# A change to a kernel

A Trainium2 kernel in raw Bass. Each change is traced through the code before it is run; then its result is given, and at the end why.

## The inputs

From the reference program:

~~~python
kernel_name = 'mk_hybrid_d2_jaxref_r8_5ebb2f'
~~~

The reference program's inputs, by name, type and shape:

~~~text
L0_attn_a_x: float32 [4, 512, 128]
L0_attn_a_w_qkv: float32 [128, 384]
L0_attn_a_b_qkv: float32 [384]
L0_attn_a_w_out: float32 [128, 128]
L0_attn_a_b_out: float32 [128]
L0_attn_a_w1_rpe: float32 [1, 32]
L0_attn_a_b1_rpe: float32 [32]
L0_attn_a_w2_rpe: float32 [32, 16]
L0_attn_a_b2_rpe: float32 [16]
L0_attn_b_Wq: float32 [128, 128]
L0_attn_b_Wk: float32 [128, 128]
L0_attn_b_Wv: float32 [128, 128]
L0_attn_b_Wo: float32 [128, 128]
L0_attn_b_bo: float32 [128]
L0_attn_b_gamma: float32 [128]
L0_attn_b_beta: float32 [128]
L0_ffn_gate_w: float32 [8, 128]
L0_ffn_w1: float32 [8, 128, 512]
L0_ffn_w2: float32 [8, 512, 128]
L1_attn_a_w_in: float32 [128, 512]
L1_attn_a_conv_w: float32 [256, 1, 4]
L1_attn_a_conv_b: float32 [256]
L1_attn_a_w_xproj: float32 [256, 32]
L1_attn_a_w_dt: float32 [256, 256]
L1_attn_a_b_dt: float32 [256]
L1_attn_a_A_log: float32 [256, 16]
L1_attn_a_D: float32 [256]
L1_attn_a_w_out: float32 [256, 128]
L1_attn_a_ln_g: float32 [128]
L1_attn_a_ln_b: float32 [128]
L1_attn_b_Wq: float32 [128, 128]
L1_attn_b_Wk: float32 [128, 128]
L1_attn_b_Wv: float32 [128, 128]
L1_attn_b_Wb: float32 [128, 4]
L1_attn_b_conv_q: float32 [128, 1, 4]
L1_attn_b_conv_k: float32 [128, 1, 4]
L1_attn_b_conv_v: float32 [128, 1, 4]
L1_attn_b_g: float32 [32]
L1_attn_b_Wo: float32 [128, 128]
L1_ffn_gate_weight: float32 [32, 128]
L1_ffn_gate_bias: float32 [32]
L1_ffn_w_gate: float32 [32, 128, 64]
L1_ffn_w_up: float32 [32, 128, 64]
L1_ffn_w_down: float32 [32, 64, 128]
L1_ffn_shared_w_gate: float32 [128, 64]
L1_ffn_shared_w_up: float32 [128, 64]
L1_ffn_shared_w_down: float32 [64, 128]
L1_ffn_anchor_w_gate: float32 [16, 128, 32]
L1_ffn_anchor_w_up: float32 [16, 128, 32]
L1_ffn_anchor_w_down: float32 [16, 32, 128]
~~~

## The kernel

This version passes the check below. Parts that the changes do not touch are left out, as marked.

~~~python
from contextlib import ExitStack
import concourse.bass as bass
from concourse import mybir
F32 = mybir.dt.float32
F32R = mybir.dt.float32r
BF16 = mybir.dt.bfloat16
I32 = mybir.dt.int32
ALU = mybir.AluOpType
ACT = mybir.ActivationFunctionType
AX_X = mybir.AxisListType.X
P = 128
B, T, D = 4, 512, 128
NT = B * T // P
TPB = T // P
# ... lines 15 to 23 left out
        self.ident = self.sb("ident", [P, P])
        self.ident16 = self.sb("ident16", [P, P], BF16)
        self.eps = self.sb("eps", [P, 1])
        self.bank = [ctx.enter_context(nc.psum_tensor(f"bank{i}", [P, 512], F32)) for i in range(8)]
    def sb(self, name, shape, dt=F32, ctx=None):
        return (ctx or self.ctx).enter_context(self.nc.sbuf_tensor(name, shape, dt))
    def sem(self, name):
        s = self.nc.alloc_semaphore(name=name)
        self.own.append(s)
        return s
# ... lines 34 to 38 left out
    def __init__(self, eng, sem, waited=None):
        self.eng, self.sem, self.n, self.base, self.waited = eng, sem, 0, 0, waited
# ... lines 41 to 51 left out
def bcast(ap, *dims):
    return bass.AP(ap.tensor, ap.offset, [ap.ap[0], *dims])
class Norm:
# ... lines 55 to 81 left out
    def normalise(self, dve, link):
# ... lines 83 to 85 left out
        for j in range(NT):
            dve.tensor_scalar(k.xn[:, j, :], k.x[:, j, :], self.mv[:, j, 0:1], self.rstd[:, j:j + 1],
                              ALU.subtract, ALU.mult).then_inc(self.xn_ready, 1)
    def tensor(self, pe, src=None, ready=None):
        k = self.k
        src = k.xn if src is None else src
# ... lines 92 to 97 left out
    def scalar_copy(self, act):
        k = self.k
        for g in range(B):
            act.wait_ge(self.turned, g + 1)
            act.activation(k.xnT[:, g * T:(g + 1) * T], k.bank[g][:], ACT.Copy).then_inc(self.xnT_ready, 1)
def layer_attention(k, tag, w_qkv, b_qkv, w_out, b_out, w1_rpe, b1_rpe, w2_rpe, b2_rpe):
    nc = k.nc
    HID, H = w2_rpe.shape
    HD = D // H
    PARTS = 8
    LIVE = 6 * HD
# ... lines 109 to 114 stand in the diff
    VW = 32
    STEPS = 8
    LAG = 11
    LAST = GROUPS * STEPS
    RING1, RING2, NPT, NSLOT = 3, 3, 8, 3
    PRODUCTS = [(0, 0), (0, 1), (1, 0), (1, 1), (0, 2), (2, 0)]
    with ExitStack() as ctx:
        def sb(name, shape, dt=F32):
            return k.sb(f"{tag}_{name}", shape, dt, ctx)
        def sem(name):
            return k.sem(f"{tag}_{name}")
# ... lines 126 to 130 left out
        w1c = sb("w1c", [HID, 1])
        b1c = sb("b1c", [HID, 1])
# ... lines 133 to 149 stand in the diff
        part = sb("part", [P, 2, 3, NT, D], BF16)
        stack = sb("stack", [P, NSLOT, 2, TPB, GH, PARTS, HD], BF16)
        qkT = sb("qkT", [P, NSLOT, 2, 2, T], BF16)
        qmT = sb("qmT", [P, 2, 2, T], BF16)
# ... lines 154 to 158 left out
        mag = probT[0:HID, 2:4, :].rearrange("p a t -> p (a t)")
        curve = rel[0:H]
# ... lines 161 to 166 stand in the diff
        loaded_bias, loaded_parts = [sem("loaded_bias0"), sem("loaded_bias1")], [sem("loaded_parts0"), sem("loaded_parts1")]
        order, pool_order, act_order = sem("order"), sem("pool_order"), sem("act_order")
        rel_ready, curve_turned, curve_ready, curve_split, curve_stored = (
            sem("rel_ready"), sem("curve_turned"), sem("curve_ready"), sem("curve_split"), sem("curve_stored"))
        turn_ready, ident_ready, reversed_done, xnR_ready = sem("turn_ready"), sem("ident_ready"), sem("reversed"), sem("xnR_ready")
# ... lines 172 to 174 left out
        scored, biased, scored_back, exped = sem("scored"), sem("biased"), sem("scored_back"), sem("exped")
        mixed, mixT_ready, mix_back, o_ready = sem("mixed"), sem("mixT_ready"), sem("mix_back"), sem("o_ready")
        o_turned, oT_ready, projected, added, x_ready = sem("o_turned"), sem("oT_ready"), sem("projected"), sem("added"), sem("x_ready")
        FIRST, END = -STEPS, (GROUPS - 1) * STEPS + 2 * LAG + 1
# ... lines 179 to 192 left out
        def _(sp):
# ... lines 194 to 199 left out
            sp.dma_start(wout[:], w_out).then_inc(loaded_w, 16)
# ... lines 201 to 221 stand in the diff
            link = Link(pool, pool_order)
            pool.iota(rel, [[1, SPAN]], base=1 - T, channel_multiplier=0, allow_small_or_imprecise_dtypes=True).then_inc(rel_ready, 1)
# ... lines 224 to 227 left out
            for slot in range(NSLOT):
# ... lines 229 to 234 left out
            pool.tensor_tensor(k.x[:], k.x[:], bcast(bout[:, 0:1], (0, NT), (1, D)), ALU.add).then_inc(x_ready, 1)
            def split(b):
                tiles = slice(b * TPB, (b + 1) * TPB)
                pool.wait_ge(qkv_ready, (b + 1) * TPB)
                for s in range(2):
                    whole, left = rest[:, 0, :, :], rest[:, 1, :, :]
# ... lines 241 to 248 left out
            for n in range(GROUPS + 1):
                if 0 < n < B:
                    split(n)
                if n < GROUPS:
                    g, b = n // B, n % B
                    tiles, columns = slice(b * TPB, (b + 1) * TPB), slice(g * GH * HD, (g + 1) * GH * HD)
                    if n >= NSLOT:
                        pool.wait_ge(turned, turn_place[n - NSLOT, 1, True] + 1)
                    for s in range(2):
                        for r, pair in enumerate(PRODUCTS):
                            last = pool.tensor_copy(stack[:, n % NSLOT, s, :, :, r, :], part[:, s, pair[s], tiles, columns].rearrange("p j (h d) -> p j h d", d=HD))
                    last.then_inc(stacked, 1)
                if n:
                    g, b = (n - 1) // B, (n - 1) % B
                    tiles, columns = slice(b * TPB, (b + 1) * TPB), slice(g * GH * HD, (g + 1) * GH * HD)
# ... lines 264 to 267 left out
        @block.scalar
# ... lines 269 to 275 stand in the diff
            act.wait_ge(loaded_r, 64)
            link(act.activation(mag, mag, ACT.Relu, bias=b1c[:, 0:1], scale=w1c[:, 0:1]))
            norm.scalar_copy(act)
            for i in range(2):
# ... lines 280 to 286 stand in the diff
                bank = k.bank[7][:].bitcast(BF16)
                if maxima:
                    act.activation(qmT[:, n % 2, hp, :], bank[:, 0:T], ACT.Copy).then_inc(copied, 1)
                else:
                    act.activation(qkT[:, n % NSLOT, hp, :, :].rearrange("p s t -> p (s t)"), bank, ACT.Copy).then_inc(copied, 1)
            def exp(u):
                act.wait_ge(scored_back, u + 1)
                if u >= NPT:
                    act.wait_ge(mixed, (u - NPT) // GH + 1)
                act.activation(probT[:, u % NPT, :], k.bank[3 + u % RING2][:], ACT.Exp).then_inc(exped, 1)
            for step in range(FIRST, END):
# ... lines 298 to 303 left out
                if n is not None:
# ... lines 305 to 307 left out
                    act.activation(mixT[:, n % 2, :], k.bank[6][:], ACT.Copy).then_inc(mixT_ready, 1)
            for g in range(B):
                act.wait_ge(o_turned, g + 1)
                act.activation(oT[:, g * T:(g + 1) * T], k.bank[g][:], ACT.Copy).then_inc(oT_ready, 1)
        @block.vector
        def _(dve):
# ... lines 314 to 320 left out
            dve.tensor_tensor(mag, mag, side, ALU.mult).then_inc(side_ready, 1)
# ... lines 322 to 325 left out
            def split_first_batch():
                dve.wait_ge(qkv_ready, TPB)
                for s in range(2):
                    left = rest[:, s, :, :]
                    for i in range(3):
                        src = qk[:, 0:TPB, s, :] if i == 0 else left
                        last = dve.tensor_copy(part[:, s, i, 0:TPB, :], src)
                        if i < 2:
                            link(last)
                            link(dve.tensor_tensor(left, src, part[:, s, i, 0:TPB, :], ALU.subtract))
# ... lines 336 to 338 left out
            for t in range(NT):
# ... lines 340 to 344 left out
                dve.scalar_tensor_tensor(qk[:, t, 0, :], ps[:, 0:D], SCALE, bqkv[:, 0:D], ALU.mult, ALU.add)
# ... lines 346 to 352 stand in the diff
                n, r, e = u // (2 * STEPS), u // 2 % STEPS, u % 2
                hp, j = r // TPB, r % TPB
# ... lines 355 to 357 left out
                first = bcast(bias[:, n // B % 2, 2 * hp + e, T - P + j * P:T - P + j * P + 1], (-P, TPB), (1, P))
                dve.tensor_tensor_reduce(out=neg[:, u % 2, :].rearrange("p (c i) -> p c i", i=P), in0=k.bank[u % RING1][:].rearrange("p (c i) -> p c i", i=P),
                                         in1=first, scale=-1.0, scalar=3e38, op0=ALU.add, op1=ALU.min,
                                         accum_out=nmax[:, n % 2, hp, j, e:e + 1]).then_inc(biased, 1)
            def lay_maxima(n, hp):
                dve.wait_ge(biased, (2 * n + hp + 1) * STEPS)
                if n or hp:
                    dve.wait_ge(m_ready, 2 * n + hp)
                src, slots = nmax[:, n % 2, hp, :, :], stack[:, n % NSLOT, 0, :, 2 * hp:2 * hp + 2, :, 0]
# ... lines 367 to 369 left out
            for step in range(END):
                n, r = step // STEPS, step % STEPS
                if step < LAST:
                    if r == 0 and n % B == 0:
                        dve.wait_ge(loaded_bias[n // B % 2], 16 * (n // B // 2 + 1))
# ... lines 375 to 381 left out
                if n is not None:
# ... lines 383 to 389 left out
                    dve.tensor_tensor(dst, ov[:, :, :, 0:HD], rsum[:].unsqueeze(3).to_broadcast([P, TPB, GH, HD]), ALU.mult).then_inc(o_ready, 1)
# ... lines 391 to 396 left out
        def _(pe):
            pe.wait_ge(act_order, 1)
            for i in range(2):
                pe.matmul(k.bank[4 + i][0:H, :], w2[:], mag[:, i * T:(i + 1) * T], start=True, stop=True).then_inc(curve_turned, 1)
# ... lines 401 to 408 left out
            for t in range(NT):
# ... lines 410 to 412 left out
                    pe.wait_ge(qkv_ready, t - 3)
# ... lines 414 to 420 stand in the diff
                if maxima:
                    pe.wait_ge(m_ready, 2 * n + hp + 1)
# ... lines 423 to 426 left out
                backs = sum(group_at(at, 2 * LAG) is not None for at in range(step))
# ... lines 428 to 435 left out
            def score(step):
                n, r = step // STEPS, step % STEPS
                hp, j = r // TPB, r % TPB
                if j == 0:
                    pe.wait_ge(copied, turn_place[n, hp, False] + 1)
                for e in range(2):
                    u, rows = 2 * step + e, slice(64 * e, 64 * e + LIVE)
                    if u >= RING1:
                        pe.wait_ge(biased, u - RING1 + 1)
                    pe.matmul(k.bank[u % RING1][:], qkT[rows, n % NSLOT, hp, 0, j * P:(j + 1) * P], qkT[rows, n % NSLOT, hp, 1, :],
                              start=True, stop=True).then_inc(scored, 1)
            def score_back(at):
                n, r = at // STEPS, at % STEPS
                c, hp = r // 2, r % 2
# ... lines 450 to 466 stand in the diff
                    pe.wait_ge(v1_ready, n + 1)
                    if n:
                        pe.wait_ge(mixT_ready, n)
                for h in range(GH):
                    last = pe.matmul(k.bank[6][VW * h:VW * (h + 1), :], v1[:, n % 2, c, h, :], probT[:, (n * 2 * STEPS + GH * c + h) % NPT, :],
                                     start=(c == 0), stop=(c == TPB - 1), tile_position=(0, VW * h))
# ... lines 473 to 503 left out
def layer_moe_experts(k, tag, gate_w, w1, w2):
    nc = k.nc
    E, F = w1.shape[0], w1.shape[2]
# ... lines 507 to 509 left out
    R = B * E
    assert CAP == P and CAP % 8 == 0 and E % 2 == 0 and FT == B
    with ExitStack() as ctx:
        def sb(name, shape, dt=F32):
            return k.sb(f"{tag}_{name}", shape, dt, ctx)
        def sem(name):
            return k.sem(f"{tag}_{name}")
# ... lines 517 to 526 left out
        rows = sb("rows", [R, 2, T])
# ... lines 528 to 545 left out
        loaded_w = [sem("loaded_w0"), sem("loaded_w1")]
# ... lines 547 to 557 left out
        def _(sp):
            sp.dma_start(gw[:], gate_w).then_inc(loaded_gw, 16)
            sp.sem_inc(w_used, 2)
            with sp.Fori(0, E // 2) as i:
                for s in range(2):
                    sp.wait_ge(w_used, i * 2 + s + 1)
                    sp.dma_start(w1s[:, s, :], w1[bass.ds(i * 2 + s, 1), :, :].rearrange("e d f -> d (e f)")).then_inc(loaded_w[s], 16)
# ... lines 565 to 567 left out
        def _(pool):
# ... lines 569 to 573 left out
            for i in range(2):
                pool.wait_ge(part_made, i + 1)
                pool.tensor_tensor(left[:], k.xn[:] if i == 0 else left[:], xpart[:, i, :, :], ALU.subtract).then_inc(part_taken, 1)
            pool.wait_ge(slots_ready, 1)
            with pool.Fori(0, E // 2) as i:
                for s in range(2):
                    pool.wait_ge(pick_used, i * 2 + s + 1)
                    pool.tensor_copy(own[:, s, :], slots[:, bass.ds(i * 2 + s, 1), :].rearrange("p e j -> p (e j)")).then_inc(own_ready, 1)
# ... lines 582 to 743 left out
def layer_linear_attention(k, tag, Wq, Wk, Wv, Wo, bo, gamma, beta):
    nc = k.nc
    with ExitStack() as ctx:
        def sb(name, shape, dt=F32):
            return k.sb(f"{tag}_{name}", shape, dt, ctx)
        def sem(name):
            return k.sem(f"{tag}_{name}")
# ... lines 751 to 773 left out
        loaded_w = sem("loaded_w")
# ... lines 775 to 782 left out
        def _(sp):
            for dst, src in ((wqv[:, 0:D], Wq), (wqv[:, D:2 * D], Wv), (wk[:], Wk), (wo[:], Wo)):
                sp.dma_start(dst, src).then_inc(loaded_w, 16)
            for dst, src in ((bov, bo), (gam, gamma), (bet, beta)):
                sp.dma_start(dst[:], src.partition_broadcast(P)).then_inc(loaded_w, 16)
        @block.gpsimd
        def _(pool):
# ... lines 790 to 792 left out
            pool.tensor_tensor(xb[:], k.xn[:], bcast(bov[:, 0:1], (0, NT), (1, D)), ALU.add).then_inc(pool_order, 1)
            pool.tensor_tensor(k.x[:], k.x[:], bcast(bet[:, 0:1], (0, NT), (1, D)), ALU.add).then_inc(pool_order, 1)
        @block.scalar
        def _(act):
            norm.scalar_sqrt(act)
            norm.scalar_copy(act)
            for t in range(NT):
                act.wait_ge(qmax_ready, t + 1)
                act.wait_ge(v_ready, t + 1)
                act.activation(qe[:, t, :], k.bank[4 + t % 2][:, 0:D], ACT.Exp, bias=nqmax[:, t:t + 1], accum_out=qsum[:, t:t + 1]).then_inc(qe_ready, 1)
            for b in range(B):
                act.wait_ge(kmax_ready, b + 1)
                act.activation(keT[:, b, :], k.bank[6 + b % 2][:], ACT.Exp, bias=nkmax[:, b:b + 1], accum_out=ksum[:, b:b + 1]).then_inc(ke_ready, 1)
            for b in range(B):
                act.wait_ge(q_turned, b + 1)
                act.activation(qeT[:, b, :], k.bank[2 + b % 2][:], ACT.Copy).then_inc(qT_copied, 1)
# ... lines 809 to 896 left out
def layer_scan(k, tag, w_in, conv_w, conv_b, w_xproj, w_dt, b_dt, A_log, Dskip, w_out, ln_g, ln_b):
    nc = k.nc
    DI, N = A_log.shape
    TAPS = conv_w.shape[2]
    C = DI // P
    G2 = 4 // C
# ... lines 903 to 908 stand in the diff
        def sem(name):
            return k.sem(f"{tag}_{name}")
        norm = Norm(k, tag, ctx)
        both = sb("both", [P, 2, NT])
# ... lines 913 to 916 left out
        win = sb("win", [D, 2 * DI])
# ... lines 918 to 924 stand in the diff
        z2 = sb("z2", [P, NT, D])
        xp = sb("xp", [P, C, B, TAPS - 1 + T])
        xc = sb("xc", [P, C, B, T])
# ... lines 928 to 941 stand in the diff
        bc_done, bc_ready, dt_done, dt_ready, soft_ready = sem("bc_done"), sem("bc_ready"), sem("dt_done"), sem("dt_ready"), sem("soft_ready")
        dtx_ready, skip_ready = sem("dtx_ready"), sem("skip_ready")
        bT_done, bT_ready, dtx_turned, diag_ready, pushed = sem("bT_done"), sem("bT_ready"), sem("dtx_turned"), sem("diag_ready"), sem("pushed")
# ... lines 945 to 954 stand in the diff
            sp.dma_start(win[:], w_in).then_inc(loaded_w, 16)
            sp.dma_start(cw[:], conv_w.rearrange("(c p) a k -> p c (a k)", p=P)).then_inc(loaded_w, 16)
# ... lines 957 to 964 stand in the diff
            sp.dma_start(lngb[:, 1:2], ln_b.rearrange("(d a) -> d a", a=1)).then_inc(loaded_w, 16)
        @block.gpsimd
        def _(pool):
# ... lines 968 to 995 stand in the diff
                act.wait_ge(norm.turned, g + 1)
                act.activation(k.xnT[:, g * T:(g + 1) * T], k.bank[g][:], ACT.Identity, bias=lngb[:, 1:2], scale=lngb[:, 0:1])\
                   .then_inc(norm.xnT_ready, 1)
            def silu(b):
                for c in range(C):
                    act.wait_ge(conv_ready, b * C + c + 1)
                    act.activation(xc[:, c, b, :], xc[:, c, b, :], ACT.Silu).then_inc(xc_ready, 1)
            act.wait_ge(pool_order, 1)
            for b in range(B):
                for m in range(2 * C):
# ... lines 1006 to 1008 left out
                    if m < C:
                        act.activation(xp[:, m, b, TAPS - 1:], bank[:], ACT.Copy).then_inc(xz_copied, 1)
# ... lines 1011 to 1013 left out
                    silu(b - 1)
# ... lines 1015 to 1021 stand in the diff
                    link(act.activation(dtx[:, c, b, :], k.bank[i % 4][:], ACT.Abs, bias=cols[:, 1, c:c + 1]))
                    act.activation(dtx[:, c, b, :], dtx[:, c, b, :], ACT.Exp, scale=-1.0).then_inc(dt_ready, 1)
            act.wait_ge(dt_ready, C * B)
            for c in range(C):
                act.activation(dtx[:, c, :, :], dtx[:, c, :, :], ACT.Ln, bias=1.0).then_inc(soft_ready, 1)
# ... lines 1027 to 1046 stand in the diff
            for t in range(NT):
                last = dve.bn_stats(norm.stats[:, t, :], k.x[:, t, :])
# ... lines 1049 to 1056 left out
            for t in range(NT):
                dve.tensor_scalar(z2[:, t, :], k.x[:, t, :], norm.mv[:, t, 0:1], both_rstd[:, 1, t:t + 1],
                                  ALU.subtract, ALU.mult).then_inc(z2_ready, 1)
            dve.tensor_scalar(grow[:], both_rstd[:, 0, :], 1.0, None, ALU.add)
            dve.scalar_tensor_tensor(shift[:], norm.mv[:, :, 0], -1.0, both_rstd[:, 0, :], ALU.mult, ALU.mult).then_inc(shift_ready, 1)
            dve.wait_ge(loaded_w, 16 * (NW + 1))
            dve.wait_ge(pool_order, 1)
            for b in range(B):
                for c in range(C):
                    dve.wait_ge(xz_copied, b * 2 * C + c + 1)
                    link(dve.tensor_scalar(xc[:, c, b, :], xp[:, c, b, 0:T], cw[:, c, 0:1], cols[:, 0, c:c + 1], ALU.mult, ALU.add))
                    for j in range(1, TAPS):
                        last = dve.scalar_tensor_tensor(xc[:, c, b, :], xp[:, c, b, j:j + T], cw[:, c, j:j + 1], xc[:, c, b, :], ALU.mult, ALU.add)
                        if j < TAPS - 1:
# ... lines 1071 to 1084 stand in the diff
                link(dve.tensor_tensor(dt_[:, c, :, :], dt_[:, c, :, :], dtx[:, c, :, :], ALU.add))
                dve.tensor_tensor(dtx[:, c, :, :], dt_[:, c, :, :], xc[:, c, :, :], ALU.mult).then_inc(dtx_ready, 1)
            dve.wait_ge(bT_done, 1)
            dve.wait_ge(dtx_ready, C)
            for c in range(C):
                dve.tensor_scalar(xc[:, c, :, :], xc[:, c, :, :], cols[:, 2, c:c + 1], None, ALU.mult).then_inc(skip_ready, 1)
            for b in range(B):
                dve.wait_ge(dtx_turned, b * C + 2)
                dve.tensor_copy(dtxT[:, b * TPB:(b + 1) * TPB, 1, :], k.bank[b * C + 1][:].rearrange("p (j d) -> p j d", d=P)).then_inc(dtxT_ready[1], 1)
            def scan(q):
                i = q % UN
                dve.wait_ge(keep_ready, q + 1)
                dve.wait_ge(pushed, q + 1)
                if q >= UN:
# ... lines 1099 to 1110 stand in the diff
                    c, b = i % C, g * G2 + i // C
                    dve.tensor_tensor(zs[:, c, b, :], zs[:, c, b, :], k.bank[i][:], ALU.mult).then_inc(gated, 1)
            for q in range(UNITS):
                scan(q)
                if q % Q == GATE_AT and q > Q:
                    gate(q // Q - 1)
                if q:
                    weigh(q - 1)
            weigh(UNITS - 1)
            gate(B // G2 - 1)
# ... lines 1121 to 1126 left out
        def _(pe):
            norm.tensor(pe, z2, z2_ready)
            pe.wait_ge(loaded_w, 16 * (NW + 1))
# ... lines 1130 to 1135 left out
                    pe.matmul(k.bank[4 + i % 4][:], win[:, m * P:(m + 1) * P], k.xnT[:, b * T:(b + 1) * T], start=True, stop=True).then_inc(xz_done, 1)
            pe.wait_ge(xz_copied, 2 * C * B)
# ... lines 1138 to 1144 stand in the diff
                    if i >= 4:
                        pe.wait_ge(gated, i - 3)
# ... lines 1147 to 1157 stand in the diff
            pe.wait_ge(bT_ready, 1)
            for b in range(B):
                for c in range(C):
# ... lines 1161 to 1195 stand in the diff
                for i in range(UN):
# ... lines 1197 to 1211 stand in the diff
            pe.wait_ge(gated, C * B + C * B)
# ... lines 1213 to 1218 left out
def layer_moe_tokens(k, tag, gate_weight, gate_bias, w_gate, w_up, w_down, s_gate, s_up, s_down, a_gate, a_up, a_down):
    nc = k.nc
    E, I = w_gate.shape[0], w_gate.shape[2]
# ... lines 1222 to 1225 left out
    ET, AT = E * I // P, L * AI // P
# ... lines 1227 to 1232 left out
    RING, LAG = 3, 2
    U = B * TILES
    with ExitStack() as ctx:
        def sb(name, shape, dt=F32):
            return k.sb(f"{tag}_{name}", shape, dt, ctx)
        def sem(name):
            return k.sem(f"{tag}_{name}")
# ... lines 1240 to 1255 left out
        sc, cw, rest = (k.xnT[:, i * T:(i + 1) * T].rearrange("p (j e) -> p j e", e=E) for i in range(3))
        masked, low, work, work1 = (k.xn[:, i * TPB:(i + 1) * TPB, :].rearrange("p a (b e) -> p (a b) e", e=E) for i in range(4))
# ... lines 1258 to 1274 left out
        spread = sb("spread", [P, (ET + AT) * P], BF16)
# ... lines 1276 to 1283 left out
        loaded_gw, loaded_early, loaded_in, loaded_w = sem("loaded_gw"), sem("loaded_early"), sem("loaded_in"), sem("loaded_w")
# ... lines 1285 to 1295 left out
        NE, NI, NW = 4, 2, 3
# ... lines 1297 to 1400 left out
        def _(dve):
# ... lines 1402 to 1468 left out
            def add_acc(c):
                dve.wait_ge(acc_turned, c + 1)
                xc = k.x[:, c * TPB:(c + 1) * TPB, :].rearrange("p j d -> p (j d)")
# ... lines 1472 to 1571 left out
def layer_delta(k, tag, Wq, Wk, Wv, Wb, conv_q, conv_k, conv_v, g, Wo):
    nc = k.nc
    H = Wb.shape[1]
# ... lines 1575 to 1579 left out
    with ExitStack() as ctx:
        def sb(name, shape, dt=F32):
            return k.sb(f"{tag}_{name}", shape, dt, ctx)
        def sem(name):
            return k.sem(f"{tag}_{name}")
# ... lines 1585 to 1620 left out
        loaded_w = sem("loaded_w")
# ... lines 1622 to 1633 left out
        NW = 5 + 3 + H
# ... lines 1635 to 1818 left out
        def _(pe):
# ... lines 1820 to 1849 left out
            for n in range(2 * B):
# ... lines 1851 to 1854 left out
                for j in range(TPB):
                    src = (kb[:, b, j * P:(j + 1) * P], s3[:, 2, b, j * P:(j + 1) * P])[i]
# ... lines 1857 to 1929 left out
def build(nc, a, out):
    with ExitStack() as ctx:
        k = Core(nc, ctx)
        x_loaded, made = k.sem("x_loaded"), k.sem("made")
        with nc.Block() as block:
            @block.sync
            def _(sp):
                sp.dma_start(k.x[:], a["L0_attn_a_x"].rearrange("b (j p) d -> p (b j) d", p=P)).then_inc(x_loaded, 16)
                sp.wait_ge(x_loaded, 16)
            @block.gpsimd
            def _(pool):
                link = Link(pool, made)
                link(pool.memset(k.eps[:], LN_EPS))
                pool.memset(k.ident16[:], 0.0)
                link(pool.memset(k.ident[:], 0.0))
                for m in (k.ident, k.ident16):
                    pool.affine_select(out=m[:], in_=m[:], compare_op=ALU.not_equal, fill=1.0,
                                       base=0, pattern=[[-1, P]], channel_multiplier=1)
        l0a = [a[f"L0_attn_a_{n}"] for n in ("w_qkv", "b_qkv", "w_out", "b_out", "w1_rpe", "b1_rpe", "w2_rpe", "b2_rpe")]
        l0f = [a[f"L0_ffn_{n}"] for n in ("gate_w", "w1", "w2")]
        l0b = [a[f"L0_attn_b_{n}"] for n in ("Wq", "Wk", "Wv", "Wo", "bo", "gamma", "beta")]
        l1a = [a[f"L1_attn_a_{n}"] for n in ("w_in", "conv_w", "conv_b", "w_xproj", "w_dt", "b_dt", "A_log", "D", "w_out",
                                             "ln_g", "ln_b")]
        l1b = [a[f"L1_attn_b_{n}"] for n in ("Wq", "Wk", "Wv", "Wb", "conv_q", "conv_k", "conv_v", "g", "Wo")]
        l1f = [a[f"L1_ffn_{n}"] for n in ("gate_weight", "gate_bias", "w_gate", "w_up", "w_down", "shared_w_gate", "shared_w_up",
                                          "shared_w_down", "anchor_w_gate", "anchor_w_up", "anchor_w_down")]
        layers = [("la", layer_attention, l0a), ("lb", layer_moe_experts, l0f), ("lc", layer_linear_attention, l0b),
                  ("ld", layer_moe_experts, l0f), ("le", layer_scan, l1a), ("lf", layer_moe_tokens, l1f),
                  ("lg", layer_delta, l1b), ("lh", layer_moe_tokens, l1f)]
        for n in PHASES:
            tag, layer, args = layers[n]
            k.next_layer()
            layer(k, tag, *args)
        k.next_layer()
        stored = k.sem("stored")
        with nc.Block() as block:
            @block.sync
            def _(sp):
                sp.dma_start(out.rearrange("b (j p) d -> p (b j) d", p=P), k.x[:]).then_inc(stored, 16)
                sp.wait_ge(stored, 16)
# ... lines 1970 to 1993 left out
~~~

## The check

Each version is built for the chip and then run in the instruction-level simulator with its race detector on. The run must end, and the outputs must be finite and agree with the reference within bounds. A version can fail by a data race, a semaphore race, a deadlock, NaN or inf, wrong values, a read of memory that it has not written, or a refusal by the build. The simulator fills memory that was never written with NaN and refuses most reads of bytes that still belong to an earlier tile.

## Change 1, to the kernel above

~~~diff
--- before.py
+++ after.py
@@ -109,6 +109,8 @@
     SCALE = float(HD) ** -0.5
     SPAN = 2 * T
     WIDE = 2 * T - P
+    CG = 32
+    LONG = 2 * T - CG
     GH = 4
     NG = H // GH
     GROUPS = NG * B
@@ -133,17 +135,14 @@
         w2 = sb("w2", [HID, H])
         b2c = sb("b2c", [H, 1])
         turn = sb("turn", [P, P])
-        ident_r = sb("ident_r", [P, P], F32R)
+        spread = sb("spread", [3 * CG, CG], BF16)
         scratch = nc.dram_tensor(f"{tag}_scratch", [H, SPAN], F32)
-        scratch_high = nc.dram_tensor(f"{tag}_scratch_high", [H, SPAN], F32)
-        scratch_low = nc.dram_tensor(f"{tag}_scratch_low", [H, SPAN], F32)
+        scratch_parts = nc.dram_tensor(f"{tag}_scratch_parts", [3, H, SPAN], BF16)
         table = sb("table", [P, 2, NT * 2 * D])
         bias = table[:, :, 0:GH * WIDE].rearrange("p s (h w) -> p s h w", w=WIDE)
         qk = table[:, 1, :].rearrange("p (t s d) -> p t s d", s=2, d=D)
-        bias_high = sb("bias_high", [P, 2, GH, WIDE], F32R)
-        bias_low = sb("bias_low", [P, 2, GH, WIDE], F32R)
-        curve_high = bias_high[0:H, 1, :, :].rearrange("p h w -> p (h w)")[:, 0:SPAN]
-        curve_low = bias_low[0:H, 1, :, :].rearrange("p h w -> p (h w)")[:, 0:SPAN]
+        bias_parts = sb("bias_parts", [3 * CG, 2, GH, LONG], BF16)
+        curve_parts = bias_parts[0:H, 1, :, :].rearrange("p h w -> p (h w)")[:, 0:3 * SPAN].rearrange("p (i s) -> p i s", s=SPAN)
         v = k.xn
         v1 = sb("v1", [P, 2, TPB, GH, VW])
         rest = sb("rest", [P, 2, TPB, D])
@@ -161,6 +160,7 @@
         xnR = probT[:, 4:8, :].rearrange("p a t -> p (a t)")
         mixT = sb("mixT", [P, 2, T])
         side = mixT[0:HID, :, :].rearrange("p a t -> p (a t)")
+        curve_left = side[0:H]
         rsum = sb("rsum", [P, TPB, GH])
         o, oT = k.xn, k.xnT
         loaded_w, loaded_r = sem("loaded_w"), sem("loaded_r")
@@ -201,21 +201,21 @@
             sp.dma_start(bout[:], b_out.partition_broadcast(P)).then_inc(loaded_w, 16)
             sp.wait_ge(curve_ready, 2)
             sp.dma_start(scratch[:, :], curve).then_inc(curve_stored, 16)
-            sp.wait_ge(curve_split, 2)
-            sp.dma_start(scratch_high[:, :], curve_high.bitcast(F32)).then_inc(curve_stored, 16)
-            sp.dma_start(scratch_low[:, :], curve_low.bitcast(F32)).then_inc(curve_stored, 16)
-            sp.wait_ge(curve_stored, 48)
+            sp.wait_ge(curve_split, 4)
+            sp.dma_start(scratch_parts.rearrange("i h s -> h i s"), curve_parts).then_inc(curve_stored, 16)
+            sp.wait_ge(curve_stored, 32)
             for g in range(NG):
                 if g == 1:
                     sp.wait_ge(parts_made, 2 + B - 1)
                 if g >= 2:
                     sp.wait_ge(biased, (g - 1) * B * 2 * STEPS)
-                src = [bass.AP(d, g * GH * SPAN, [[1, P], [SPAN, GH], [1, WIDE]]) for d in (scratch, scratch_high, scratch_low)]
-                sp.dma_start(bias[:, g % 2, :, :], src[0]).then_inc(loaded_bias[g % 2], 16)
+                whole = bass.AP(scratch, g * GH * SPAN, [[1, P], [SPAN, GH], [1, WIDE]])
+                sp.dma_start(bias[:, g % 2, :, :], whole).then_inc(loaded_bias[g % 2], 16)
                 if g >= 2:
                     sp.wait_ge(scored_back, (g - 1) * B * 2 * STEPS)
-                sp.dma_start(bias_high[:, g % 2, :, :].bitcast(F32), src[1]).then_inc(loaded_parts[g % 2], 16)
-                sp.dma_start(bias_low[:, g % 2, :, :].bitcast(F32), src[2]).then_inc(loaded_parts[g % 2], 16)
+                for i in range(3):
+                    part_i = bass.AP(scratch_parts, (i * H + g * GH) * SPAN, [[1, CG], [SPAN, GH], [1, LONG]])
+                    sp.dma_start(bias_parts[i * CG:(i + 1) * CG, g % 2, :, :], part_i).then_inc(loaded_parts[g % 2], 16)
         @block.gpsimd
         def _(pool):
             k.clear_past()
@@ -269,7 +269,9 @@
         def _(act):
             link = Link(act, act_order)
             norm.scalar_sqrt(act)
-            act.activation(ident_r[:], k.ident[:], ACT.Copy).then_inc(ident_ready, 1)
+            for i in range(3):
+                at = slice(i * CG, (i + 1) * CG)
+                act.activation(spread[at, :], k.ident16[at, at], ACT.Copy).then_inc(ident_ready, 1)
             act.wait_ge(side_ready, 1)
             act.activation(mag, mag, ACT.Ln, bias=1.0).then_inc(logd, 1)
             act.wait_ge(side_ready, 2)
@@ -280,7 +282,9 @@
                 act.wait_ge(curve_turned, i + 1)
                 act.activation(curve[:, i * T:(i + 1) * T], k.bank[4 + i][0:H, :], ACT.Identity, bias=b2c[:, 0:1]).then_inc(curve_ready, 1)
             act.wait_ge(curve_ready, 2)
-            act.activation(curve_high, curve, ACT.Copy).then_inc(curve_split, 1)
+            act.activation(curve_parts[:, 0, :], curve, ACT.Copy).then_inc(curve_split, 1)
+            act.wait_ge(curve_split, 2)
+            act.activation(curve_parts[:, 1, :], curve_left, ACT.Copy).then_inc(curve_split, 1)
             def copy_turn(step):
                 n, hp, maxima = turn_at[step]
                 act.wait_ge(turned, turn_place[turn_at[step]] + 1)
@@ -346,7 +350,10 @@
                 dve.tensor_tensor(qk[:, t, 1, :], ps[:, D:2 * D], bqkv[:, D:2 * D], ALU.add).then_inc(qkv_ready, 1)
                 if t == 0:
                     dve.wait_ge(curve_split, 1)
-                    dve.tensor_tensor(curve_low, curve, curve_high.bitcast(F32), ALU.subtract).then_inc(curve_split, 1)
+                    dve.tensor_tensor(curve_left, curve, curve_parts[:, 0, :], ALU.subtract).then_inc(curve_split, 1)
+                if t == 2:
+                    dve.wait_ge(curve_split, 3)
+                    dve.tensor_tensor(curve_parts[:, 2, :], curve_left, curve_parts[:, 1, :], ALU.subtract).then_inc(curve_split, 1)
                 if t == TPB - 1:
                     split_first_batch()
             def reduce_max(u):
@@ -414,7 +421,7 @@
                 pe.matmul(k.bank[4 + t % 4][:, 0:D], k.xnT[:, t * P:(t + 1) * P], wqkv[:, 0:D], start=True, stop=True)
                 pe.matmul(k.bank[4 + t % 4][:, D:3 * D], xnR[:, t * P:(t + 1) * P], wqkv[:, D:3 * D], start=True, stop=True).then_inc(qkv_done, 1)
             pe.wait_ge(qkv_ready, NT)
-            pe.wait_ge(ident_ready, 1)
+            pe.wait_ge(ident_ready, 3)
             def turn_parts(step):
                 n, hp, maxima = turn_at[step]
                 place = turn_place[turn_at[step]]
@@ -450,17 +457,19 @@
                 if r < 2:
                     pe.wait_ge(copied, turn_place[n, hp, True] + 1)
                 if r == 0 and n % B == 0:
-                    pe.wait_ge(loaded_parts[n // B % 2], 32 * (n // B // 2 + 1))
+                    pe.wait_ge(loaded_parts[n // B % 2], 48 * (n // B // 2 + 1))
                 for e in range(2):
                     u, rows = 2 * at + e, slice(64 * e, 64 * (e + 1))
                     if u >= RING2:
                         pe.wait_ge(exped, u - RING2 + 1)
-                    pe.matmul(k.bank[3 + u % RING2][:], qkT[rows, n % NSLOT, hp, 1, c * P:(c + 1) * P], qmT[rows, n % 2, hp, :], start=True, stop=False)
+                    pe.matmul(k.bank[3 + u % RING2][:], qkT[rows, n % NSLOT, hp, 1, c * P:(c + 1) * P], qmT[rows, n % 2, hp, :], start=True, stop=True)
                 for e in range(2):
                     u, w0 = 2 * at + e, T - P - c * P
-                    pe.matmul(k.bank[3 + u % RING2][:], ident_r[:], bias_high[:, n // B % 2, 2 * hp + e, w0:w0 + T], start=False, stop=False)
-                    pe.matmul(k.bank[3 + u % RING2][:], ident_r[:], bias_low[:, n // B % 2, 2 * hp + e, w0:w0 + T], start=False, stop=True)\
-                        .then_inc(scored_back, 1)
+                    for i in range(P // CG):
+                        w = w0 + i * CG
+                        last = pe.matmul(k.bank[3 + u % RING2][i * CG:(i + 1) * CG, :], spread[:], bias_parts[:, n // B % 2, 2 * hp + e, w:w + T],
+                                         start=False, stop=True, skip_group_check=True, tile_position=(0, i * CG))
+                    last.then_inc(scored_back, 1)
             def mix(n, c):
                 pe.wait_ge(exped, n * 2 * STEPS + GH * (c + 1))
                 if c == 0:
@@ -903,6 +912,11 @@
     UN = G2 * C
     Q = N * UN
     UNITS = (B // G2) * Q
+    NW = 12
+    LAG, GATE_AT, PAIRS, DIAGS = 3, 3, 3, 4
+    def unit(q):
+        g, k2, v = q // Q, q % Q // (2 * UN), q % (2 * UN)
+        return g, v // (2 * C), v // 2 % C, 2 * k2 + v % 2
     with ExitStack() as ctx:
         def sb(name, shape, dt=F32):
             return k.sb(f"{tag}_{name}", shape, dt, ctx)
@@ -918,7 +932,7 @@
         cw = sb("cw", [P, C, TAPS])
         cols = sb("cols", [P, 3, C])
         lngb = sb("lngb", [D, 2])
-        wx2 = sb("wx2", [P, C, 2, 2 * N])
+        wx3 = sb("wx3", [P, C, 3, 2 * N])
         wdt = sb("wdt", [P, C, DI])
         wout = sb("wout", [P, C, D])
         A = sb("A", [P, C, N])
@@ -928,14 +942,17 @@
         zs = sb("zs", [P, C, B, T])
         dt_ = sb("dt", [P, C, B, T])
         dtx = sb("dtx", [P, C, B, T])
-        bc = sb("bc", [2 * 2 * N, B, T], F32R)
-        spread = sb("spread", [2 * 2 * N, N, P], F32R)
+        bc = sb("bc", [3 * 2 * N, B, T], BF16)
+        rest = sb("rest", [3 * 2 * N, 2, T])
+        mid = sb("mid", [3 * 2 * N, 2, T], BF16)
+        rows_b = sb("rows_b", [2 * N, B, T])
+        spread = sb("spread", [3 * 2 * N, N, P], BF16)
         keep = sb("keep", [P, B, T])
         bT = sb("bT", [P, NT, N])
         dtxT = sb("dtxT", [P, NT, C, P])
-        diag = sb("diag", [P, 2, G2 * TPB, P])
+        diag = sb("diag", [P, DIAGS, TPB, P])
         h = sb("h", [P, B, T])
-        hc = sb("hc", [P, 2, UN, T])
+        hc = sb("hc", [P, PAIRS, 2, T])
         loaded_w = sem("loaded_w")
         order, pool_order, act_order = sem("order"), sem("pool_order"), sem("act_order")
         z2_ready, xz_done, xz_copied, conv_ready, xc_ready = sem("z2_ready"), sem("xz_done"), sem("xz_copied"), sem("conv_ready"), sem("xc_ready")
@@ -945,10 +962,9 @@
         dtxT_ready = [sem("dtxT_by_act"), sem("dtxT_by_dve")]
         c_done, keep_ready = sem("c_done"), sem("keep_ready")
         spread_ready, shift_ready, bc_high, paired = sem("spread_ready"), sem("shift_ready"), sem("bc_high"), sem("paired")
+        rows_ready, rest_ready, mid_ready = sem("rows_ready"), sem("rest_ready"), sem("mid_ready")
         scanned, hc_ready, summed, gated = sem("scanned"), sem("hc_ready"), sem("summed"), sem("gated")
         out_done, added, x_ready = sem("out_done"), sem("added"), sem("x_ready")
-        NW = 11
-        LAG, GATE_AT = 3, 5
         block = ctx.enter_context(nc.Block())
         @block.sync
         def _(sp):
@@ -957,8 +973,8 @@
             for i, v in enumerate((conv_b, b_dt, Dskip)):
                 sp.dma_start(cols[:, i, :], v.rearrange("(c p) -> p c", p=P), allow_slow_non_contiguous=True).then_inc(loaded_w, 16)
             sp.dma_start(A[:], A_log.rearrange("(c p) n -> p c n", p=P)).then_inc(loaded_w, 16)
-            for r in range(2):
-                sp.dma_start(wx2[:, :, r, :], w_xproj.rearrange("(c p) n -> p c n", p=P)).then_inc(loaded_w, 16)
+            for r in range(3):
+                sp.dma_start(wx3[:, :, r, :], w_xproj.rearrange("(c p) n -> p c n", p=P)).then_inc(loaded_w, 16)
             sp.dma_start(wdt[:], w_dt.rearrange("(c p) n -> p c n", p=P)).then_inc(loaded_w, 16)
             sp.dma_start(wout[:], w_out.rearrange("(c p) n -> p c n", p=P)).then_inc(loaded_w, 16)
             sp.dma_start(lngb[:, 0:1], ln_g.rearrange("(d a) -> d a", a=1)).then_inc(loaded_w, 16)
@@ -968,28 +984,33 @@
             k.clear_past()
             link = Link(pool, pool_order)
             link(pool.memset(xp[:, :, :, 0:TAPS - 1], 0.0))
-            def pair_up(r):
-                for i in range(UN):
-                    pool.wait_ge(hc_ready, (2 * r + 1) * UN + i + 1)
-                    pool.tensor_tensor(hc[:, 0, i, :], hc[:, 0, i, :], hc[:, 1, i, :], ALU.add).then_inc(paired, 1)
+            def pair_up(p):
+                pool.wait_ge(hc_ready, 2 * p + 2)
+                pool.tensor_tensor(hc[:, p % PAIRS, 0, :], hc[:, p % PAIRS, 0, :], hc[:, p % PAIRS, 1, :], ALU.add).then_inc(paired, 1)
+            def build(d):
+                g, bb, _, n = unit(d // 2 * 2 * C + d % 2)
+                if d >= DIAGS:
+                    pool.wait_ge(pushed, (d // 2 - 1) * 2 * C)
+                b = g * G2 + bb
+                column = bT[:, b * TPB:(b + 1) * TPB, n].unsqueeze(2).to_broadcast([P, TPB, P])
+                pool.tensor_tensor(diag[:, d % DIAGS, :, :], bcast(k.ident[:, 0:1], (0, TPB), (1, P)), column, ALU.mult).then_inc(diag_ready, 1)
             pool.wait_ge(bT_ready, 1)
-            for m in range(UNITS // UN):
-                g, n = m // N, m % N
-                if m >= 2:
-                    pool.wait_ge(pushed, (m - 1) * UN)
-                column = bT[:, g * G2 * TPB:(g + 1) * G2 * TPB, n].unsqueeze(2).to_broadcast([P, G2 * TPB, P])
-                pool.tensor_tensor(diag[:, m % 2, :, :], bcast(k.ident[:, 0:1], (0, G2 * TPB), (1, P)), column, ALU.mult).then_inc(diag_ready, 1)
-                if m >= 3 and m % 2:
-                    pair_up((m - 3) // 2)
-            pair_up(UNITS // UN // 2 - 1)
+            for d in range(DIAGS):
+                build(d)
+            for blk in range(UNITS // (2 * C)):
+                pair_up(2 * blk)
+                for d in (2 * blk + DIAGS, 2 * blk + DIAGS + 1):
+                    if d < UNITS // C:
+                        build(d)
+                pair_up(2 * blk + 1)
         @block.scalar
         def _(act):
             link = Link(act, act_order)
             act.wait_ge(norm.var_ready, 1)
             act.activation(both_std[:], both[:], ACT.Sqrt).then_inc(norm.std_ready, 1)
-            for i in range(2):
+            for i in range(3):
                 rows = slice(2 * N * i, 2 * N * (i + 1))
-                act.activation(spread[rows, :, :], k.ident[rows, 2 * N * i + N:2 * N * (i + 1)].unsqueeze(2).to_broadcast([2 * N, N, P]), ACT.Copy)\
+                act.activation(spread[rows, :, :], k.ident16[rows, 2 * N * i + N:2 * N * (i + 1)].unsqueeze(2).to_broadcast([2 * N, N, P]), ACT.Copy)\
                    .then_inc(spread_ready, 1)
             act.wait_ge(loaded_w, 16 * (NW + 1))
             for g in range(B):
@@ -1015,7 +1036,11 @@
             silu(B - 1)
             for b in range(B):
                 act.wait_ge(bc_done, b + 1)
-                act.activation(bc[:, b, :], k.bank[4 + b][0:4 * N, :], ACT.Copy).then_inc(bc_high, 1)
+                act.activation(rows_b[:, b, :], k.bank[4 + b][0:2 * N, :], ACT.Copy).then_inc(rows_ready, 1)
+                act.activation(bc[:, b, :], k.bank[4 + b][0:6 * N, :], ACT.Copy).then_inc(bc_high, 1)
+                act.wait_ge(rest_ready, b + 1)
+                act.activation(bc[2 * N:4 * N, b, :], rest[2 * N:4 * N, b % 2, :], ACT.Copy)
+                act.activation(mid[4 * N:6 * N, b % 2, :], rest[4 * N:6 * N, b % 2, :], ACT.Copy).then_inc(mid_ready, 1)
                 for c in range(C):
                     i = b * C + c
                     act.wait_ge(dt_done, i + 1)
@@ -1027,20 +1052,20 @@
             link(act.activation(A[:].rearrange("p c n -> p (c n)"), A[:].rearrange("p c n -> p (c n)"), ACT.Exp))
             link(act.activation(A[:].rearrange("p c n -> p (c n)"), A[:].rearrange("p c n -> p (c n)"), ACT.Copy, scale=-1.0))
             act.wait_ge(bT_done, 1)
-            act.activation(bT[:].rearrange("p t n -> p (t n)"), k.bank[4][:, 0:NT * N], ACT.Copy).then_inc(bT_ready, 1)
+            act.activation(bT[:], k.bank[4][:].rearrange("p (t n) -> p t n", n=2 * N)[:, :, 0:N], ACT.Copy).then_inc(bT_ready, 1)
             for b in range(B):
                 act.wait_ge(dtx_turned, b * C + 1)
                 act.activation(dtxT[:, b * TPB:(b + 1) * TPB, 0, :], k.bank[b * C][:].rearrange("p (j d) -> p j d", d=P), ACT.Copy)\
                    .then_inc(dtxT_ready[0], 1)
             act.wait_ge(shift_ready, 1)
             for q in range(UNITS):
-                g, n, i = q // Q, q % Q // UN, q % UN
+                g, bb, c, n = unit(q)
                 if UN <= q < UN + NT:
                     t = q - UN
                     act.activation(k.x[:, t, :], k.x[:, t, :], ACT.Identity, bias=shift[:, t:t + 1], scale=grow[:, t:t + 1]).then_inc(x_ready, 1)
                 if q >= UN:
                     act.wait_ge(scanned, q - UN + 1)
-                act.activation(keep[:, i, :], dt_[:, i % C, g * G2 + i // C, :], ACT.Exp, scale=A[:, i % C, n:n + 1]).then_inc(keep_ready, 1)
+                act.activation(keep[:, q % UN, :], dt_[:, c, g * G2 + bb, :], ACT.Exp, scale=A[:, c, n:n + 1]).then_inc(keep_ready, 1)
         @block.vector
         def _(dve):
             link = Link(dve, order)
@@ -1071,14 +1096,15 @@
                             link(last)
                     last.then_inc(conv_ready, 1)
             for b in range(B):
-                low = slice(2 * N, 4 * N)
                 dve.wait_ge(bc_high, b + 1)
-                dve.tensor_tensor(bc[low, b, :], k.bank[4 + b][low, :], bc[low, b, :].bitcast(F32), ALU.subtract).then_inc(bc_ready, 1)
+                dve.tensor_tensor(rest[:, b % 2, :], k.bank[4 + b][0:6 * N, :], bc[:, b, :], ALU.subtract).then_inc(rest_ready, 1)
                 for c in range(C):
                     i = b * C + c
                     dve.wait_ge(dt_done, i + 1)
                     dve.wait_ge(dt_ready, i + 1)
                     dve.tensor_scalar(dt_[:, c, b, :], k.bank[i % 4][:], cols[:, 1, c:c + 1], 0.0, ALU.add, ALU.max).then_inc(gated, 1)
+                dve.wait_ge(mid_ready, b + 1)
+                dve.tensor_tensor(bc[4 * N:6 * N, b, :], rest[4 * N:6 * N, b % 2, :], mid[4 * N:6 * N, b % 2, :], ALU.subtract).then_inc(bc_ready, 1)
             dve.wait_ge(gated, C * B)
             for c in range(C):
                 dve.wait_ge(soft_ready, c + 1)
@@ -1099,12 +1125,13 @@
                     dve.wait_ge(hc_ready, q - UN + 1)
                 dve.tensor_tensor_scan(h[:, i, :], keep[:, i, :], k.bank[4 + q % 2][:], 0.0, ALU.mult, ALU.add).then_inc(scanned, 1)
             def weigh(q):
-                m, i = q // UN, q % UN
+                _, _, _, n = unit(q)
+                p = q // 2
                 dve.wait_ge(scanned, q + 1)
-                dve.wait_ge(c_done, q // C + 1)
-                if m >= 2:
-                    dve.wait_ge(paired if m % 2 else summed, (m // 2 - 1) * UN + i + 1)
-                dve.tensor_tensor(hc[:, m % 2, i, :], h[:, i, :], k.bank[6 + i // C][:], ALU.mult).then_inc(hc_ready, 1)
+                dve.wait_ge(c_done, q // (2 * C) * 2 + n % 2 + 1)
+                if p >= PAIRS:
+                    dve.wait_ge(paired if n % 2 else summed, p - PAIRS + 1)
+                dve.tensor_tensor(hc[:, p % PAIRS, n % 2, :], h[:, q % UN, :], k.bank[6 + n % 2][:], ALU.mult).then_inc(hc_ready, 1)
             def gate(g):
                 dve.wait_ge(summed, (g + 1) * Q // 2)
                 for i in range(UN):
@@ -1138,7 +1165,7 @@
             for b in range(B):
                 pe.wait_ge(xc_ready, (b + 1) * C)
                 for c in range(C):
-                    last = pe.matmul(k.bank[4 + b][0:2 * 2 * N, :], wx2[:, c, :, :].rearrange("p r n -> p (r n)"), xc[:, c, b, :], start=(c == 0), stop=(c == C - 1))
+                    last = pe.matmul(k.bank[4 + b][0:3 * 2 * N, :], wx3[:, c, :, :].rearrange("p r n -> p (r n)"), xc[:, c, b, :], start=(c == 0), stop=(c == C - 1))
                 last.then_inc(bc_done, 1)
                 for m in range(C):
                     i = b * C + m
@@ -1147,11 +1174,11 @@
                     for c in range(C):
                         last = pe.matmul(k.bank[i % 4][:], wdt[:, c, m * P:(m + 1) * P], xc[:, c, b, :], start=(c == 0), stop=(c == C - 1))
                     last.then_inc(dt_done, 1)
-            pe.wait_ge(bc_ready, B)
+            pe.wait_ge(rows_ready, B)
+            pe.wait_ge(rest_ready, B)
             for t in range(NT):
                 b, j = t // TPB, t % TPB
-                for c in range(C):
-                    last = pe.matmul(k.bank[4][:, t * N:(t + 1) * N], xc[:, c, b, j * P:(j + 1) * P], wx2[:, c, 0, 0:N], start=(c == 0), stop=(c == C - 1))
+                last = pe.transpose(k.bank[4][:, t * 2 * N:(t + 1) * 2 * N], rows_b[:, b, j * P:(j + 1) * P], k.ident[0:2 * N, 0:2 * N])
             last.then_inc(bT_done, 1)
             pe.wait_ge(gated, C * B)
             pe.wait_ge(dtx_ready, C)
@@ -1161,35 +1188,33 @@
                     for j in range(TPB):
                         last = pe.transpose(k.bank[b * C + c][:, j * P:(j + 1) * P], dtx[:, c, b, j * P:(j + 1) * P], k.ident[:])
                     last.then_inc(dtx_turned, 1)
-            pe.wait_ge(spread_ready, 2)
+            pe.wait_ge(spread_ready, 3)
+            pe.wait_ge(bc_ready, B)
             pe.wait_ge(skip_ready, C)
             for ready in dtxT_ready:
                 pe.wait_ge(ready, B)
             def push(q):
-                g, i = q // Q, q % UN
-                if i == 0:
-                    pe.wait_ge(diag_ready, q // UN + 1)
+                g, bb, c, n = unit(q)
+                d = q // (2 * C) * 2 + n % 2
+                pe.wait_ge(diag_ready, d + 1)
                 if q >= 2:
                     pe.wait_ge(scanned, q - 1)
                 for j in range(TPB):
-                    t = (g * G2 + i // C) * TPB + j
-                    last = pe.matmul(k.bank[4 + q % 2][:, j * P:(j + 1) * P], dtxT[:, t, i % C, :], diag[:, q // UN % 2, i // C * TPB + j, :],
+                    last = pe.matmul(k.bank[4 + q % 2][:, j * P:(j + 1) * P], dtxT[:, (g * G2 + bb) * TPB + j, c, :], diag[:, d % DIAGS, j, :],
                                      start=True, stop=True)
                 last.then_inc(pushed, 1)
-            def spread_c(r):
-                m, bb = r // G2, r % G2
-                g, n = m // N, m % N
-                if r >= G2:
-                    pe.wait_ge(hc_ready, (r - G2 + 1) * C)
-                pe.matmul(k.bank[6 + bb][:], spread[:, n, :], bc[:, g * G2 + bb, :], start=True, stop=True).then_inc(c_done, 1)
-            def accumulate(r):
-                i = r % UN
-                pe.wait_ge(paired, r + 1)
-                pe.matmul(k.bank[i][:], k.ident[:], hc[:, 0, i, :], start=False, stop=False, skip_group_check=True).then_inc(summed, 1)
+            def spread_c(d):
+                g, bb, _, n = unit(d // 2 * 2 * C + d % 2)
+                if d >= 2:
+                    pe.wait_ge(hc_ready, (d // 2 - 1) * 2 * C + 2 * C - 2 + n % 2 + 1)
+                pe.matmul(k.bank[6 + n % 2][:], spread[:, n, :], bc[:, g * G2 + bb, :], start=True, stop=True).then_inc(c_done, 1)
+            def accumulate(p):
+                pe.wait_ge(paired, p + 1)
+                pe.matmul(k.bank[p % UN][:], k.ident[:], hc[:, p % PAIRS, 0, :], start=False, stop=False, skip_group_check=True).then_inc(summed, 1)
             def accumulate_at(step):
                 q = step - LAG
-                if q >= 0 and q // UN % 2:
-                    accumulate(q // UN // 2 * UN + q % UN)
+                if q >= 0 and q % 2:
+                    accumulate(q // 2)
             def open_sums(g):
                 if g:
                     pe.wait_ge(gated, C * B + g * UN)
@@ -1197,15 +1222,15 @@
                     pe.matmul(k.bank[i][:], k.ident[:], xc[:, i % C, g * G2 + i // C, :], start=True, stop=False, skip_group_check=True)
             push(0)
             push(1)
-            for r in range(G2):
-                spread_c(r)
+            for d in range(2):
+                spread_c(d)
             for q in range(UNITS):
                 if q + 2 < UNITS:
                     push(q + 2)
                 if q == 0 or q % Q == GATE_AT + 1 and q > Q:
                     open_sums(q // Q)
-                if q % C == C - 1 and q // C + G2 < UNITS // C:
-                    spread_c(q // C + G2)
+                if q >= 2 * C and q % (2 * C) < 2:
+                    spread_c(q // (2 * C) * 2 + q % (2 * C))
                 accumulate_at(q)
             for step in range(UNITS, UNITS + LAG):
                 accumulate_at(step)
~~~

### Trace

1. Inventory.
 - Attention constants: `CG = 32`, `LONG = 2T-32 = 992`.
 - Attention buffers: `ident_r`, `bias_high` and `bias_low` go. BF16 `spread` [96,32], `bias_parts` [96,2,GH,992], `scratch_parts` and `curve_parts` (slot 1) come. `curve_left` aliases `side`, inside `mixT`.
 - SP: `curve_split` 4, `curve_stored` 32, three loads per group on `loaded_parts`.
 - ACT/DVE: `curve_split` becomes a four-link chain. `ident_ready` becomes 3.
 - PE `score_back`: four column-tile matmuls per bank, wait 48.
 - Scan: `NW` 12, `unit(q)` reorders units, three-part `bc`, new `rest`, `mid`, `rows_b`, `DIAGS` 4, `PAIRS` 3.

2. Shapes. `LIVE = 6*HD` rows at stride 64 and `PARTS = 8` suggest HD=8, H=16, GH=4, NG=4, GROUPS=16. `curve_parts` takes 3*1024=3072 elements of a 4*992=3968 row, so it fits. The largest element in `part_i` (i=2, g=3) is (32+12)*1024+31+3072+991 = 49150, below 49152. In bounds.

3. Is the split chain ordered? ACT writes part 0 (1). DVE waits 1 and writes `curve_left` (2). ACT waits 2 and writes part 1 (3). DVE at t=2 waits 3 and writes part 2 (4). SP waits 4. Each value has one possible producer, so no semaphore race arises.
 Could ACT's wait for 2 stall DVE's t=0? That needs `qkv_done` from PE, which needs `xnT`. `norm.scalar_copy(act)` stands before the wait, as do both `curve_ready` increments. PE at t>=4 waits `qkv_ready` t-3, and t=5 needs 2, which DVE gives before its t=2 wait for 3. No cycle.

4. Does `curve_left` clobber live `side`? The last printed reader is `dve.tensor_tensor(mag, mag, side, ALU.mult)`, and the curve itself comes from `mag` through PE, so that read is over. The next writer is `mixT` by ACT. It follows `mixed`, then `exped`, then `scored_back`, then `loaded_parts`, issued by SP after `curve_split` 4. Closed. Lines 314-320 and 322-325 are left out. `curve = rel[0:H]` already needs enough partitions.

5. Is slot 1 overwritten before its store? The g=1 loads follow `sp.wait_ge(curve_stored, 32)`, where exactly two DMAs of 16 add up to 32, so both have fully landed. Slot counts: g=0 gives 48 and g=2 gives 96, matched by `48 * (n // B // 2 + 1)`. The g=2 load waits `scored_back` 1*4*16=64, all of group 0's uses. The three DMAs share a semaphore, but only their full total is waited on.

6. Bias arithmetic. `bias_parts[i*32+r, ., w]` is part i of curve[w+r]. `spread[i*32+r, c]` is 1 at r=c, so K=96 sums the three parts at row r. Output row 32i+r needs curve[32i+r+w0+t], and w=w0+32i gives that. The last trip has w=384+96=480, w+512=992=LONG. Both operands are BF16 and the output is fp32 in one bank. Three bf16 parts carry about 24 mantissa bits.

7. Accumulate or overwrite? The first matmul is start=True over 128 partitions and 512 columns of bank 3+u%3. By the Trainium skill's PSUM page its write sets the bits on all four quadrants, and `last_mm` changes nothing, so the four start=False matmuls add. Their outputs start at partitions 0/32/64/96 with `tile_position=(0, i*CG)`, the column match demanded. Different column tiles may share a bank. Can the row tiles collide? The product of e=1 uses rows 64-127 and the bias uses rows 0-95. They share rows 64-95, so they are not disjoint row tiles. e=0 overlaps too. `last.then_inc` on the last tile is sound, as matmuls complete in program order.

8. Scan shapes. `bank[b*C+1]` for b=3 forces C=2; the rearrange of 512 columns by 2N into NT=16 forces N=16. Then G2=2, UN=4, Q=64, UNITS=128. DMAs: win 1, cw 1, cols 3, A 1, wx3 3, wdt 1, wout 1, lngb 2 = 13 = NW+1.
 Space growth is rows_b 8192 + rest 4096 + mid 2048 + wx 256 - spread 4096 - bc 4096 - hc 4096 = 2304 bytes. The printed scan and core buffers come to roughly 199 KB against about 213 KB (208 KiB). Left-out allocations prevent an exact total.

9. `bc` build. ACT writes `rows_b[0:32]` and `bc[0:96]`, then `bc_high`. DVE writes `rest = psum - bc`. ACT, after `rest_ready`, overwrites `bc[32:64]` and writes `mid[64:96]`. DVE, after `mid_ready`, writes `bc[64:96] = rest - mid`. The rows hold high, middle and low. Partition starts are 0, 32, 64, and each DVE pair starts in one quadrant.
 Is `rest` slot 0 reused too soon at b=2? DVE passed `mid_ready` 1 at the end of b=0, after ACT's two reads. `mid` slot 0 at b=2: ACT waits `rest_ready` 3, issued after DVE's b=0 subtraction on a FIFO engine. Same-engine RAW on `rest` is covered by `mid_ready`.
 Deadlock? DVE waits `dt_ready`, which ACT gives after `mid_ready`; ACT's `rest_ready` comes from DVE's first instruction. PE at i=4 needs `gated` 1. It runs.

10. Bank 4 reuse. Transposes wait `rows_ready` 4 and `rest_ready` 4; the latter follows `bc_high`, so all readers are done. Input [32,128], identity [32,32], output [128,32] fp32; 16*32=512 columns. ACT takes `[:, :, 0:N]`, the B columns, and C rows 16..31 are picked by `ident16[rows, 32i+16:32i+32]`. PE waits `bT_ready` before `dtx` reuses bank 4. `spread_c` is behind `bc_ready` 4, which covers ACT's middle write through `mid_ready`.

11. `unit(q)`: q=0,1 give (bb0,c0,n0),(n1); q=5 gives bb1,c0,n1; q=8 gives n=2; q=127 gives g1,bb1,c1,n15. Bank p%4 equals 2*bb+c, matching `open_sums`. `build(d)` for d=3 calls unit(5): bb1,n1, and push(5),push(7) use d=3. `build(4)` waits `pushed` 4, just past the users of d=0 (q=0,2). Correct, also for d=63: 120.

12. `weigh`: q=6 has p=3, even, waits `summed` 1 (slot 0 read by PE); q=7 waits `paired` 1 (slot 1 read by Pool). `c_done` for q=6 is 3, from spread_c(2). `spread_c(2)` overwrites bank 6 after `hc_ready` 3, i.e. weigh(2); `spread_c(3)` after 4, i.e. weigh(3). Bank 6+d%2 equals 6+n%2. `h` slot reuse is held by `hc_ready` q-3, `keep` by `scanned` q-3.

13. Deadlock over the schedule. weigh(2p) needs accumulate(p-3), issued at step 2p-2. There push(2p) needs `scanned` 2p-1, given before weigh(2p-2). Pool's pair_up(p-3) needs `hc_ready` 2p-4 and builds already pushed far enough. At step 4, spread_c(2) needs weigh(2), done before weigh(4). Is push(8) at step 6 fed? build(4) follows pair_up(0), `hc_ready` 2. Yes.

14. Group change. accumulate(31) is at step 66. DVE's gate(0) at q=67 waits `summed` 32. open_sums(1) at step 68 waits `gated` 12, and accumulate(32) comes in the same step after it. push(69) at step 67 needs scan(67), before the gate. Last: accumulate(63) at step 130, gate(1) waits 64, PE waits `gated` 16. Closed.

15. Weighing. No failing place was found. The riskiest new access is bank 3+u%3 written by four start=False column tiles; the full-bank start=True product closes it. Second is the changed gate offset: `GATE_AT + 1` = 4 with LAG 3 opens the sums just before accumulate(32). Residual doubt rests on the left-out lines and the builder's view of a K=96 tile. The forecast is a pass.

Verdict before the run: it passes the check (chance of passing: 84 in 100).

### Result

The version passed the check. It also gave the right result on a Trainium2 chip.

## Why change 1 passed

A near version failed with a data race:

~~~text
PsumBankConflict: PSUM bank conflict (core 0): DVE READ(bank4) and the earlier Activation READ(bank4) both use PSUM bank 4, partitions 0-31, and nothing orders them: the earlier instruction is Activation instruction #518 and engine DVE is only synchronized with Activation instructions through #517.
Prior Instruction I-9061 : ACT Activation out=[dt.float32@le_rows_b_set:[[2048, 32], [1, 512]]] in=[dt.float32@bank4_set:[[512, 32], [1, 512]], 0, 1, 0] func=ActivationFunctionType.Copy  update:S[le_rows_ready]++1
[cut]
~~~

From that version to this one:

~~~diff
--- before.py
+++ after.py
@@ -1037,6 +1037,6 @@
             for b in range(B):
                 act.wait_ge(bc_done, b + 1)
+                act.activation(rows_b[:, b, :], k.bank[4 + b][0:2 * N, :], ACT.Copy).then_inc(rows_ready, 1)
                 act.activation(bc[:, b, :], k.bank[4 + b][0:6 * N, :], ACT.Copy).then_inc(bc_high, 1)
-                act.activation(rows_b[:, b, :], k.bank[4 + b][0:2 * N, :], ACT.Copy).then_inc(rows_ready, 1)
                 act.wait_ge(rest_ready, b + 1)
                 act.activation(bc[2 * N:4 * N, b, :], rest[2 * N:4 * N, b % 2, :], ACT.Copy)
~~~

The easiest place to break is the shared read of bank `4 + b` in the `bc` build. ACT reads partitions 0-31 into `rows_b` and 0-95 into `bc`. Then DVE reads 0-95 in `rest = k.bank[4 + b][0:6 * N, :] - bc`.

The Trainium skill's PSUM page gives the rule: two engines on one bank and quadrant collide, a ScalarE read against a VectorE read included. DVE waits only for `dve.wait_ge(bc_high, b + 1)`.

In this version the `rows_b` copy stands first and the copy that increments `bc_high` stands second. Both ACT reads therefore lie at or before the instruction on which DVE waits. The message shows how the checker counts: DVE is synchronized "with Activation instructions through #517", so a wait on one ACT instruction covers the earlier ones.

In the near version the `rows_b` copy came after the `bc` copy. It was #518, its output is `le_rows_b_set` and its update is `le_rows_ready`. `bc_high` did not cover it, and DVE's read of bank 4 could overlap it on partitions 0-31. DVE's side is likely the `rest` subtraction, since the printed part of the message gives only the bank and the partitions for it. `rows_ready` is awaited by PE in the printed code, not by DVE.

The trace in hindsight. The forecast was right. Step 9 comes nearest: "ACT writes `rows_b[0:32]` and `bc[0:96]`, then `bc_high`" is the order that matters. It used this for the data in `rest` and `mid`, and never asked whether ACT and DVE could read bank `4 + b` together. Step 10's "all readers are done" holds in either order, since PE waits for `rows_ready` as well as for `rest_ready`. Step 15 put the riskiest access in bank `3+u%3` instead.



Steps 4 and 8 leaned on left-out lines, step 8 for the SBUF total. The pass settles that the build finds space. The build, simulator and chip runs also settle the doubt over the four `start=False` column tiles with K=96, for the runs made. The near version's chip behaviour is not run.

To carry over. When a change gives one engine a second read of a PSUM bank that another engine also reads, check that all of those reads lie at or before the compute instruction whose increment the other engine waits on, because the skill's PSUM page counts ScalarE and VectorE reads of one bank and quadrant as a collision.
